# A change to a kernel

A Trainium2 kernel in raw Bass. Each change is traced through the code before it is run; then its result is given, and at the end why.

## The inputs

From the reference program:

~~~python
kernel_name = 'mk_hybrid_d2_jaxref_r8_2f9783'
~~~

The reference program's inputs, by name, type and shape:

~~~text
L0_attn_a_x: float32 [4, 512, 128]
L0_attn_a_w_qkv: float32 [128, 384]
L0_attn_a_w_proj: float32 [128, 128]
L0_attn_a_q_gamma: float32 [8]
L0_attn_a_q_beta: float32 [8]
L0_attn_a_k_gamma: float32 [8]
L0_attn_a_k_beta: float32 [8]
L0_attn_b_W_dq: float32 [128, 32]
L0_attn_b_W_uq: float32 [32, 128]
L0_attn_b_W_dkv: float32 [128, 32]
L0_attn_b_W_uk: float32 [32, 128]
L0_attn_b_W_uv: float32 [32, 128]
L0_attn_b_W_o: float32 [128, 128]
L0_ffn_Wqkv: float32 [6, 128, 3072]
L0_ffn_q_scale: float32 [6, 64]
L0_ffn_k_scale: float32 [6, 64]
L0_ffn_Wo: float32 [6, 1024, 128]
L0_ffn_ln_g: float32 [6, 128]
L0_ffn_ln_b: float32 [6, 128]
L0_ffn_W1: float32 [6, 128, 682]
L0_ffn_b1: float32 [6, 682]
L0_ffn_W2: float32 [6, 341, 128]
L0_ffn_b2: float32 [6, 128]
L1_attn_a_w_qkv: float32 [128, 384]
L1_attn_a_proj_matrix: float32 [16, 8, 32]
L1_attn_a_w_out: float32 [128, 128]
L1_attn_a_b_out: float32 [128]
L1_attn_b_w_qkv: float32 [3, 16, 8, 128]
L1_attn_b_w_o: float32 [128, 128]
L1_ffn_w_gate: int32 [384, 128]
L1_ffn_w_up: int32 [384, 128]
L1_ffn_w_down: int32 [128, 384]
~~~

## The kernel

This version passes the check below. Parts that the changes do not touch are left out, as marked.

~~~python
import numpy as np
from contextlib import ExitStack
import concourse.bass as bass
from concourse import mybir
from concourse.alu_op_type import AluOpType as ALU
F32 = mybir.dt.float32
BF16 = mybir.dt.bfloat16
I32 = mybir.dt.int32
ACT = mybir.ActivationFunctionType
AX = mybir.AxisListType
P = 128
BATCH, SEQ = 4, 512
TOK = BATCH * SEQ
EPS = 1e-5
DEPTH, HEADS, HD, WIN = 6, 16, 64, 32
INNER = HEADS * HD
QKV = 3 * INNER
FF = int(P * 4 * 2 / 3)
FF_ROWS = [min(P, FF - P * j) for j in range(3)]
TB = SEQ // P
KEYS = 2 * WIN
NEG = -1e30
SH, SD = 16, 8
SG = SH // 4
NORM_SCALE = 2.0 ** 16
AHEAD = 80
class Events:
    def __init__(self, sem, counted, name):
        self.sem, self.counted, self.name = sem, counted, name
        self.start = counted.get(name, 0)
    def at(self, n):
        return n + self.start
    def past(self, n):
        self.start += n
        self.counted[self.name] = self.counted.get(self.name, 0) + n
    def leave(self, n):
        self.counted[self.name] = self.counted.get(self.name, 0) + n
class Counts:
    def __init__(self, eng, turn, per_turn):
        self.eng, self.turn, self.per_turn, self.bases, self.ahead = eng, turn, per_turn, {}, 0
    def next(self):
        after = Counts(self.eng, self.turn, self.per_turn)
        after.bases, after.ahead = self.bases, self.ahead + 1
        return after
    def wait(self, e, n):
        k = self.per_turn[e]
        if k not in self.bases:
            base = self.turn * k
            self.bases[k] = base if isinstance(base, int) else self.eng.snap(base)
        self.eng.wait_ge(e.sem, self.bases[k] + (e.start + n + self.ahead * k))
# ... lines 51 to 83 left out
class Core:
    def __init__(self, nc, ctx, d):
# ... lines 86 to 94 left out
        self.ps = ctx.enter_context(nc.psum_tensor("ps", [P, 8, 512], F32))
        self.sems, self.counted = {}, {}
        self.arena = -(-nc.sbuf_base // 32) * 32
    def sb(self, ctx, name, shape, dt=F32):
        self.names += 1
        return ctx.enter_context(self.nc.sbuf_tensor(f"{name}_{self.names}", shape, dt))
    def events(self, *names):
        for n in names:
            if n not in self.sems:
                self.sems[n] = self.ctx.enter_context(self.nc.semaphore(n))
        got = [Events(self.sems[n], self.counted, n) for n in names]
        return got[0] if len(got) == 1 else got
    def region(self, start, size):
        at = [start]
        def place(name, shape, dt=F32):
            bytes_ = int(np.prod(shape[1:])) * (2 if dt == BF16 else 4)
            self.names += 1
            tile = self.nc.alloc_sbuf_tensor_at(f"{name}_{self.names}", shape, dt, offset=self.arena + at[0])
            at[0] += -(-bytes_ // 32) * 32
            assert at[0] <= start + size, (name, at[0] - start - size)
            return tile
        return place
EARLY, LATE = (0, 68160), (68160, 126976)
class Stage:
    def __init__(self, sync, gpsimd, tensor, scalar, vector):
        self.programs = {"sync": sync, "gpsimd": gpsimd, "tensor": tensor, "scalar": scalar, "vector": vector}
def weave(eng, name, stages, joins):
    now, taken = stages[0].programs[name](eng), 0
    for after, (start, pace) in zip(stages[1:], joins):
        for _ in range(start - taken):
            next(now)
        then, taken = after.programs[name](eng), 0
        for _ in now:
            for _ in range(pace):
                next(then)
                taken += 1
        now = then
    for _ in now:
        pass
def run(core, stages, joins=()):
    with core.nc.Block() as block:
        block.sync(lambda eng: weave(eng, "sync", stages, joins))
        block.gpsimd(lambda eng: weave(eng, "gpsimd", stages, joins))
        block.tensor(lambda eng: weave(eng, "tensor", stages, joins))
        block.scalar(lambda eng: weave(eng, "scalar", stages, joins))
        block.vector(lambda eng: weave(eng, "vector", stages, joins))
EPS_COL, LN_UP_COL = 0, 1
# ... lines 142 to 148 left out
        def _(sp):
            sp.dma_start(core.ident[:, :], d["identity"]).then_inc(loaded_id.sem, 16)
            sp.dma_start(xt[:, :, :], d["L0_attn_a_x"].rearrange("b (t p) c -> p (b t) c", p=P)).then_inc(loaded.sem, 16)
        @block.gpsimd
        def _(pool):
            pool.memset(core.mean_w[:, :], 1.0 / P).then_inc(made.sem, 1)
            pool.memset(core.small[:, EPS_COL:EPS_COL + 1], EPS).then_inc(made.sem, 1)
            pool.memset(core.small[:, LN_UP_COL:LN_UP_COL + 1], float(8.0 * np.log(2.0))).then_inc(made.sem, 1)
        @block.tensor
        def _(pe):
            pe.wait_ge(loaded_id.sem, 16)
            pe.wait_ge(loaded.sem, 16)
            for k in range(TOK // P):
                bank = k // 4 % 4
                last = pe.transpose(core.ps[:, bank, k % 4 * P:k % 4 * P + P], xt[:, k, :], core.ident[:, :])
                if k % 4 == 3:
                    last.then_inc(turned.sem, 1)
        @block.vector
        def _(dve):
            dve.wait_ge(loaded_id.sem, 16)
            dve.tensor_copy(core.ident16[:, :], core.ident[:, :])
            for b in range(BATCH):
                dve.wait_ge(turned.sem, b + 1)
                dve.tensor_copy(core.x[:, b * SEQ:(b + 1) * SEQ], core.ps[:, b, :]).then_inc(moved.sem, 1)
# ... lines 173 to 179 left out
        def _(pe):
            for k in range(TOK // P):
                last = pe.transpose(core.ps[:, k // 4, k % 4 * P:k % 4 * P + P], core.x[:, k * P:k * P + P], core.ident[:, :])
                if k % 4 == 3:
                    last.then_inc(turned.sem, 1)
        @block.vector
        def _(dve):
            for b in range(BATCH):
                dve.wait_ge(turned.sem, b + 1)
                dve.tensor_copy(yt[:, b * TB:b * TB + TB, :], core.ps[:, b, :].rearrange("p (t c) -> p t c", t=TB)).then_inc(moved.sem, 1)
        @block.sync
        def _(sp):
            for b in range(BATCH):
                sp.wait_ge(moved.sem, b + 1)
                sp.dma_start(d["out"][b].rearrange("(t p) c -> p t c", p=P), yt[:, b * TB:b * TB + TB, :]).then_inc(stored.sem, 16)
            sp.wait_ge(stored.sem, 16 * BATCH)
# ... lines 196 to 206 left out
        def _(pe):
            for b in range(BATCH):
                if add_z:
                    pe.wait_ge(added.sem, added.at(b + 1))
                pe.matmul(ps[:, b, :], core.mean_w[:, :], x[:, cols[b]], start=True, stop=True).then_inc(mean.sem, 1)
            for b in range(BATCH):
                pe.wait_ge(squared.sem, squared.at(b + 1))
                pe.matmul(ps[:, 4 + b, :], core.mean_w[:, :], q[:, cols[b]], start=True, stop=True).then_inc(var.sem, 1)
        @block.vector
        def _(dve):
            if add_z:
                for b in range(BATCH):
                    dve.tensor_tensor(x[:, cols[b]], x[:, cols[b]], z[:, cols[b]], ALU.add).then_inc(added.sem, 1)
            for b in range(BATCH):
                if add_z:
                    dve.wait_ge(added.sem, added.at(b + 1))
                dve.wait_ge(mean.sem, mean.at(b + 1))
                dve.tensor_tensor(c[:, cols[b]], x[:, cols[b]], ps[:, b, :], ALU.subtract).then_inc(centred.sem, 1)
            for b in range(BATCH):
                dve.wait_ge(rstd.sem, rstd.at(b + 1))
                dve.tensor_tensor(z[:, cols[b]], c[:, cols[b]], r[:, cols[b]], ALU.mult).then_inc(done.sem, 1)
        @block.scalar
        def _(act):
            act.preload_act_table_set("natural_log_exp_and_others")
            for b in range(BATCH):
                act.wait_ge(centred.sem, centred.at(b + 1))
                act.activation(q[:, cols[b]], c[:, cols[b]], ACT.Square).then_inc(squared.sem, 1)
            for b in range(BATCH):
                act.wait_ge(var.sem, var.at(b + 1))
                act.activation(r[:, cols[b]], ps[:, 4 + b, :], ACT.Ln, bias=core.small[:, EPS_COL:EPS_COL + 1]).then_inc(ln.sem, 1)
            for b in range(BATCH):
                act.wait_ge(ln.sem, ln.at(b + 1))
                act.activation(r[:, cols[b]], r[:, cols[b]], ACT.Exp, scale=-0.5).then_inc(rstd.sem, 1)
# ... lines 240 to 243 left out
def add_z_to_x(core):
    nc, x, z = core.nc, core.x, core.z
    with nc.Block() as block:
        @block.vector
        def _(dve):
            dve.tensor_tensor(x[:, :], x[:, :], z[:, :], ALU.add)
STEPS_A_TURN = 2 * TB
TURNS = DEPTH * BATCH
STEPS = TURNS * STEPS_A_TURN
WINDOWS = SEQ // WIN
FF_AT = [P * j for j in range(3)]
PRE = 18
LN_AT = {0: -17, 1: -14, 2: -11, 3: 4}
def local_block(core, attention):
# ... lines 258 to 263 left out
    sq_done, q_kept, ln_done, inv_done, exp_done, v_kept, band_set = ev("sq_done", "q_kept", "ln_done", "inv_done", "exp_done", "v_kept", "band_set")
# ... lines 265 to 274 left out
    LAG_TR, LAG_S, LAG_PN, LAG_AV = 1, 2, 3, 4
    N_STEPS = STEPS + 12
    PJ, TQ, TK, SB, VP, PO, FB = ps[:, 0:2, :], ps[:, 2, :], ps[:, 3, :], ps[:, 4, :], ps[:, 5, :], ps[:, 6, :], ps[:, 7, :]
    FF_LOADS_A_LAYER = 3
    def item(k, lag):
        m = k - lag
        return m if 0 <= m < STEPS else None
    def row_of(turn):
        return slice(turn % BATCH * SEQ, turn % BATCH * SEQ + SEQ)
    def ff_turn(k, at):
        turn, s = divmod(k - at, STEPS_A_TURN)
        return turn - 1 if s == 0 and 0 <= turn - 1 < TURNS else None
    early, late = core.region(*EARLY), core.region(*LATE)
# ... lines 288 to 324 left out
    def ln_batch(k, lag):
        return next((b for b, at in LN_AT.items() if at == k - lag), None)
    def ln_bank(b):
        return ps[:, attention.row_bank if b < 3 else 7, :]
    def ln_tiles(b):
        return (sq[:, 0, :], sq[:, 1, :], sq[:, 1, :]) if b < 3 else (fc[:, :], fq[:, :], fq[:, :])
    def cols_of(b):
        return slice(b * SEQ, b * SEQ + SEQ)
    def sync(sp):
        def load_ff(l):
            w2d = d["L0_ffn_W2"][l]
            sp.dma_start(w1[:, l % 2, :], d["L0_ffn_W1"][l]).then_inc(ld_ff[l % 2].sem, 16)
            sp.dma_start(w2[:, l % 2, 0:2, :], w2d[0:2 * P, :].rearrange("(k p) c -> p k c", p=P)).then_inc(ld_ff[l % 2].sem, 16)
            sp.dma_start(w2[0:FF_ROWS[2], l % 2, 2, :], w2d[2 * P:FF, :]).then_inc(ld_ff[l % 2].sem, 16)
        def load_wq(l):
            sp.dma_start(wq[l % 2][:, :], d["L0_ffn_Wqkv"][l, :, 0:2 * INNER]).then_inc(ld_wq[l % 2].sem, 16)
        def load_wvo(l):
            sp.dma_start(wvo[l % 2][:, :, :], core.wvo[l].rearrange("p (j c) -> p j c", j=4)).then_inc(ld_wvo[l % 2].sem, 16)
        for k in range(-PRE, N_STEPS):
# ... lines 344 to 348 left out
                for s, name in enumerate(("L0_ffn_q_scale", "L0_ffn_k_scale")):
                    by_half = d[name].rearrange("l (e c) -> l e c", e=2)
                    for e in range(2):
                        half = by_half[:, e, :][None, :, :].to_broadcast([P, DEPTH, HD // 2])
                        sp.dma_start(scales[:, :, 0, s, e, :], half).then_inc(ld_tables.sem, 16)
                        sp.dma_start(scales[:, :, 1, s, 1 - e, :], half).then_inc(ld_tables.sem, 16)
                sp.dma_start(bandf[:, :, :], d["band"].rearrange("p (v c) -> p v c", v=2)).then_inc(ld_tables.sem, 16)
                load_wvo(0)
            if k == 0:
                attention.all_free(sp)
                load_ff(0)
                for col, name in enumerate(("L0_ffn_ln_g", "L0_ffn_ln_b", "L0_ffn_b2")):
                    sp.dma_start(ffc[:, col, :], d[name].rearrange("l p -> p l"), allow_slow_non_contiguous=True).then_inc(ld_ffc.sem, 16)
                for half in range(2):
                    for j in range(3):
                        at = half * FF + FF_AT[j]
                        sp.dma_start(ffc[0:FF_ROWS[j], 3 + 3 * half + j, :], d["L0_ffn_b1"][:, at:at + FF_ROWS[j]].rearrange("l p -> p l"), allow_slow_non_contiguous=True).then_inc(ld_ffc.sem, 16)
            l, s = divmod(k - 2, BATCH * STEPS_A_TURN)
            l += 1
            if s == 0 and 1 <= l < DEPTH:
                if l >= 2:
                    sp.wait_ge(pj_ready.sem, pj_ready.at((l - 1) * BATCH * STEPS_A_TURN))
                load_wq(l)
                if l >= 2:
                    sp.wait_ge(vp_ready.sem, vp_ready.at((l - 1) * BATCH * WINDOWS))
                load_wvo(l)
            if s == 12 and 1 <= l < DEPTH:
                if l >= 2:
                    sp.wait_ge(w2_ready.sem, w2_ready.at((l - 1) * BATCH))
                load_ff(l)
            yield
    def gpsimd(pool):
        def shifted_row(turn):
            par = turn % 2
            col = turn % BATCH * SEQ
            pool.tensor_copy(xs[0:64, par, :], z[0:64, col:col + SEQ])
            pool.tensor_copy(xs[64:P, par, 1:SEQ], z[64:P, col:col + SEQ - 1]).then_inc(xs_done.sem, 1)
        for k in range(-PRE, N_STEPS):
            if k == -PRE:
                attention.early_free(pool)
                pool.memset(xs[:, :, 0:1], 0.0).then_inc(cleared.sem, 1)
                pool.wait_ge(cleared.sem, cleared.at(1))
            if (b := ln_batch(k, 4)) is not None and b < 2:
                pool.wait_ge(l_z.sem, l_z.at(b + 1))
                shifted_row(b)
                pool.wait_ge(xs_done.sem, xs_done.at(b + 1))
            if k == 0:
                attention.all_free(pool)
                pool.memset(kt[:, :, 0:WIN], 0.0).then_inc(cleared.sem, 1)
                pool.memset(fs[:, 0:1], 0.0).then_inc(cleared.sem, 1)
                pool.wait_ge(cleared.sem, cleared.at(3))
            m = item(k, LAG_TR)
            if m is not None:
                pool.wait_ge(rope_done.sem, rope_done.at(m + 1))
                pool.tensor_tensor(ra[:, m % 2, :, :], ra[:, m % 2, :, :], rb[:, :, :], ALU.add).then_inc(sum_done.sem, 1)
            if (a := ff_turn(k, 4)) is not None:
                pool.wait_ge(z_attn.sem, z_attn.at(a + 1))
# ... lines 406 to 420 left out
            if s == 2 and 2 <= turn + 1 < TURNS:
                if turn + 1 >= BATCH:
                    pool.wait_ge(z_ffn.sem, z_ffn.at(turn + 2 - BATCH))
                else:
                    pool.wait_ge(l_z.sem, l_z.at(turn + 2))
                pool.wait_ge(pj_ready.sem, pj_ready.at(turn * STEPS_A_TURN))
                pool.wait_ge(vp_ready.sem, vp_ready.at(turn * WINDOWS))
                pool.wait_ge(qkr_done.sem, qkr_done.at(k - LAG_TR + 1))
# ... lines 429 to 437 left out
    def tensor(pe):
        def values(n):
            turn, v = divmod(n, WINDOWS)
            l = turn // BATCH
            if n % (BATCH * WINDOWS) == 0:
                pe.wait_ge(ld_wvo[l % 2].sem, ld_wvo[l % 2].at(16 * (l // 2 + 1)))
            if n:
                pe.wait_ge(v_kept.sem, v_kept.at(n))
            for j in range(4):
                last = pe.matmul(VP[32 * j:32 * j + 32, :], xs[:, turn % 2, v * WIN:v * WIN + WIN], wvo[l % 2][:, j, :], start=True, stop=True)
            last.then_inc(vp_ready.sem, 1)
        def gate(a, j):
            l = a // BATCH
            at = FF + FF_AT[j]
            pe.matmul(FB[0:FF_ROWS[j], :], w1[:, l % 2, at:at + FF_ROWS[j]], fh[:, :], start=True, stop=True).then_inc(gate_ready.sem, 1)
        def value(a, j):
            l = a // BATCH
            at = FF_AT[j]
            pe.matmul(FB[0:FF_ROWS[j], :], w1[:, l % 2, at:at + FF_ROWS[j]], fh[:, :], start=True, stop=True).then_inc(value_ready.sem, 1)
        for k in range(-PRE, N_STEPS):
            if (b := ln_batch(k, 0)) is not None:
                attention.row_free(pe)
                attention.x_final(pe, b)
                if 1 <= b < 3:
                    pe.wait_ge(l_ln.sem, l_ln.at(b))
                pe.matmul(ln_bank(b), core.mean_w[:, :], x[:, cols_of(b)], start=True, stop=True).then_inc(l_mean.sem, 1)
            if (b := ln_batch(k, 1)) is not None:
                pe.wait_ge(l_squared.sem, l_squared.at(b + 1))
                pe.matmul(ln_bank(b), core.mean_w[:, :], ln_tiles(b)[1], start=True, stop=True).then_inc(l_var.sem, 1)
            if k == 0:
                attention.all_free(pe)
                pe.wait_ge(cleared.sem, cleared.at(3))
            if (a := ff_turn(k, 9)) is not None:
                pe.wait_ge(gate_kept.sem, gate_kept.at(3 * a + 2))
                gate(a, 2)
            if (a := ff_turn(k, 10)) is not None:
                pe.wait_ge(fm_done.sem, fm_done.at(3 * a + 1))
                value(a, 1)
            m = item(k, 0)
            if m is not None:
# ... lines 478 to 521 left out
                pe.matmul(FB, core.mean_w[:, :], fs[:, :], start=True, stop=True).then_inc(mean_ready.sem, 1)
            m = item(k, LAG_AV)
            if m is not None:
                turn, s = divmod(m, STEPS_A_TURN)
                t, up = divmod(s, 2)
                pe.wait_ge(pturned.sem, pturned.at(m + 1))
                pe.wait_ge(v_kept.sem, v_kept.at(turn * WINDOWS + 4 * t + 4))
                if s == 0 and turn:
                    pe.wait_ge(z_kept.sem, z_kept.at(turn))
                for i in range(2):
                    for half in (1, 0):
                        for w in range(TB):
                            v = TB * t + w - 1 + half
                            if v < 0:
                                continue
                            last = pe.matmul(PO[32 * w:32 * w + 32, t * P:t * P + P], pt[:, m % 2, i * TB + w, half, :], vs[:, v, 2 * up + i, :],
                                             start=up == 0 and i == 0 and half == 1, stop=up == 1 and i == 1 and half == 0, skip_group_check=True)
                last.then_inc(av_ready.sem, 1)
            if (a := ff_turn(k, 7)) is not None:
# ... lines 541 to 588 left out
    def scalar(act):
        def keep_values(n):
            turn, v = divmod(n, WINDOWS)
            act.wait_ge(vp_ready.sem, vp_ready.at(n + 1))
            if turn:
                last_use = min(2 * ((v + 1) // TB) + 1, STEPS_A_TURN - 1)
                act.wait_ge(av_ready.sem, av_ready.at((turn - 1) * STEPS_A_TURN + last_use + 1))
            act.activation(vs[:, v, :, :].rearrange("p u c -> p (u c)"), VP, ACT.Copy).then_inc(v_kept.sem, 1)
        def keep_gate(a, j):
            rows = FF_ROWS[j]
            l = a // BATCH
            act.wait_ge(bias_done.sem, bias_done.at(2 * l + 2))
            act.wait_ge(gate_ready.sem, gate_ready.at(3 * a + j + 1))
            act.activation(graw[0:rows, j, :], FB[0:rows, :], ACT.Identity, bias=ffb[0:rows, l % 2, 1, j:j + 1]).then_inc(gate_kept.sem, 1)
        for k in range(-PRE, N_STEPS):
            if (b := ln_batch(k, 0)) is not None:
                act.wait_ge(l_centred.sem, l_centred.at(b + 1))
                act.activation(ln_tiles(b)[1], ln_tiles(b)[0], ACT.Square).then_inc(l_squared.sem, 1)
            if (b := ln_batch(k, 1)) is not None:
                act.wait_ge(l_var.sem, l_var.at(b + 1))
                act.activation(ln_tiles(b)[2], ln_bank(b), ACT.Ln, bias=core.small[:, EPS_COL:EPS_COL + 1]).then_inc(l_ln.sem, 1)
                act.wait_ge(l_ln.sem, l_ln.at(b + 1))
                act.activation(ln_tiles(b)[2], ln_tiles(b)[2], ACT.Exp, scale=-0.5).then_inc(l_rstd.sem, 1)
            if k == 0:
                attention.all_free(act)
            m = item(k, 0)
            if m is not None:
                act.wait_ge(pj_ready.sem, pj_ready.at(m + 1))
                if m:
                    act.wait_ge(ss_done.sem, ss_done.at(m))
                act.activation(sq[:, :, :], PJ, ACT.Square).then_inc(sq_done.sem, 1)
            if (a := ff_turn(k, 6)) is not None:
                act.wait_ge(var_ready.sem, var_ready.at(a + 1))
                act.activation(fq[:, :], FB, ACT.Ln, bias=core.small[:, EPS_COL:EPS_COL + 1]).then_inc(fln_done.sem, 1)
# ... lines 623 to 633 left out
            if (a := ff_turn(k, 3)) is not None:
                act.wait_ge(av_ready.sem, av_ready.at((a + 1) * STEPS_A_TURN))
                if a:
                    act.wait_ge(zt_ready.sem, zt_ready.at(a))
                act.activation(zt[:, :], PO, ACT.Copy).then_inc(z_kept.sem, 1)
            m = item(k, LAG_S)
            if m is not None:
# ... lines 641 to 643 left out
                for n in range(8):
                    last = act.activation(pr[:, m % 2, n, :], SB[:, n * KEYS:n * KEYS + KEYS], ACT.Exp, bias=neg[:, m % 2, n:n + 1])
                last.then_inc(exp_done.sem, 1)
            before = m
            m = item(k, LAG_TR)
# ... lines 649 to 651 left out
            if before is not None and before + 1 < STEPS:
                kind = 0 if (before + 1) % STEPS_A_TURN < 2 else 1
                act.wait_ge(exp_done.sem, exp_done.at(before + 1))
                act.activation(SB.rearrange("p (i c) -> p i c", i=2), bandf[:, kind, None, :].to_broadcast([P, 2, TB * KEYS]), ACT.Copy).then_inc(band_set.sem, 1)
            m = item(k, 0)
# ... lines 657 to 675 left out
    def vector(dve):
        def tables(l):
            for kind in range(2):
                dve.tensor_tensor(rope[l % 2][:, kind, :, :], base[:, kind, :, :],
                                  scales[:, l, kind, :, :, :].rearrange("p s e c -> p (s e c)")[:, None, :].to_broadcast([P, TB, 2 * HD]), ALU.mult).then_inc(tables_done.sem, 1)
        def product(a, j):
            rows, l = FF_ROWS[j], a // BATCH
            dve.wait_ge(value_ready.sem, value_ready.at(3 * a + j + 1))
            dve.wait_ge(gelu_done.sem, gelu_done.at(a + 1))
            dve.scalar_tensor_tensor(fm[0:rows, j, :], FB[0:rows, :], ffb[0:rows, l % 2, 0, j:j + 1], gl[0:rows, j, :], ALU.add, ALU.mult).then_inc(fm_done.sem, 1)
        for k in range(-PRE, N_STEPS):
# ... lines 687 to 692 left out
                dve.tensor_tensor(ln_tiles(b)[0], x[:, cols_of(b)], ln_bank(b), ALU.subtract).then_inc(l_centred.sem, 1)
            if (b := ln_batch(k, 2)) is not None:
                dve.wait_ge(l_rstd.sem, l_rstd.at(b + 1))
                dve.tensor_tensor(z[:, cols_of(b)], ln_tiles(b)[0], ln_tiles(b)[2], ALU.mult).then_inc(l_z.sem, 1)
            if k == -6:
                dve.wait_ge(ld_tables.sem, ld_tables.at(16 * 11))
                dve.tensor_copy(band[:, :], bandf[:, 0, :]).then_inc(tables_done.sem, 1)
                tables(0)
            if k == 0:
                attention.all_free(dve)
            m = item(k, LAG_S)
            if m is not None:
                dve.wait_ge(s_ready.sem, s_ready.at(m + 1))
                dve.tensor_reduce(neg[:, m % 2, :], SB.rearrange("p (n c) -> p n c", c=KEYS), AX.X, ALU.max, negate=True).then_inc(max_done.sem, 1)
            m = item(k, LAG_PN)
            if m is not None:
                dve.wait_ge(den_done.sem, den_done.at(m + 1))
                if m >= 2:
                    dve.wait_ge(pn_done.sem, pn_done.at(m - 1))
# ... lines 712 to 768 left out
            if m is not None:
                dve.wait_ge(exp_done.sem, exp_done.at(m + 1))
                dve.tensor_reduce(den[:, m % 2, :], pr[:, m % 2, :, :], AX.X, ALU.add).then_inc(den_done.sem, 1)
            m = item(k, LAG_PN)
# ... lines 773 to 802 left out
    for par in range(2):
        ld_wq[par].leave(16 * DEPTH // 2)
        ld_wvo[par].leave(16 * DEPTH // 2)
        ld_ff[par].leave(16 * FF_LOADS_A_LAYER * DEPTH // 2)
    def early_free(eng):
        eng.wait_ge(vp_ready.sem, vp_ready.at(TURNS * WINDOWS))
        eng.wait_ge(rope_done.sem, rope_done.at(STEPS))
        eng.wait_ge(ss_done.sem, ss_done.at(STEPS))
        eng.wait_ge(band_set.sem, band_set.at(STEPS - 1))
    def turns_free(eng):
        eng.wait_ge(tk_ready.sem, tk_ready.at(STEPS))
    def attention_free(eng):
        eng.wait_ge(av_ready.sem, av_ready.at(STEPS))
    def z_final(eng, b):
        eng.wait_ge(z_ffn.sem, z_ffn.at(TURNS - BATCH + b + 1))
    stage = Stage(sync, gpsimd, tensor, scalar, vector)
    stage.early_free, stage.turns_free, stage.attention_free, stage.z_final = early_free, turns_free, attention_free, z_final
    return stage
def swiglu(core, first):
    nc, d, x, z, ps = core.nc, core.d, core.x, core.z, core.ps
    ld_w, floated, scaled, turned, kept = core.events("sw_ld", "sw_floated", "sw_scaled", "sw_turned", "sw_kept")
    gate_mm, up_mm, y_mm, silu_done, h_done, added = core.events("sw_gate", "sw_up", "sw_y", "sw_silu", "sw_h", "sw_added")
    T = 3
    per_turn = {gate_mm: T, up_mm: T, silu_done: T, h_done: T, y_mm: 1, added: 1}
    if first:
        size = 3 * T * P * 4
        core.sw = core.region(sum(LATE) - size, size)("sw", [P, 3, T, P])
    w = core.sw
    if first:
        with ExitStack() as ctx:
            wi = core.sb(ctx, "wi", [P, 3, T, P], I32)
            wf = core.sb(ctx, "wf", [P, 3, T, P])
            block = ctx.enter_context(nc.Block())
            @block.sync
            def _(sp):
                sp.dma_start(wi[:, 0, :, :], d["L1_ffn_w_gate"].rearrange("(t p) c -> p t c", p=P)).then_inc(ld_w.sem, 16)
                sp.dma_start(wi[:, 1, :, :], d["L1_ffn_w_up"].rearrange("(t p) c -> p t c", p=P)).then_inc(ld_w.sem, 16)
                sp.dma_start(wi[:, 2, :, :], d["L1_ffn_w_down"].rearrange("p (t c) -> p t c", c=P)).then_inc(ld_w.sem, 16)
            @block.vector
            def _(dve):
                dve.wait_ge(ld_w.sem, 48)
                dve.tensor_copy(wf[:, :, :, :], wi[:, :, :, :]).then_inc(floated.sem, 1)
                dve.wait_ge(floated.sem, 1)
                dve.tensor_scalar(wf[:, :, :, :], wf[:, :, :, :], float(np.float32(1.0 / 127.0)), None, ALU.mult).then_inc(scaled.sem, 1)
                for k in range(3):
                    dve.wait_ge(turned.sem, k + 1)
                    dve.tensor_copy(w[:, k, :, :], ps[:, k, 0:T * P].rearrange("p (t c) -> p t c", t=T)).then_inc(kept.sem, 1)
            @block.tensor
            def _(pe):
                pe.wait_ge(scaled.sem, 1)
                for k in range(3):
                    for t in range(T):
                        last = pe.transpose(ps[:, k, t * P:t * P + P], wf[:, k, t, :], core.ident[:, :])
                    last.then_inc(turned.sem, 1)
# ... lines 857 to 880 left out
        def _(act):
            act.sem_inc(silu_done.sem, AHEAD)
            act.preload_act_table(ACT.Silu)
            with act.Fori(0, BATCH) as b:
                turn = Counts(act, b, per_turn)
                for t in range(T):
                    turn.wait(gate_mm, t + 1)
                    turn.wait(h_done, t + 1 - T)
                    act.activation(sg[:, t, :], ps[:, t, :], ACT.Silu).then_inc(silu_done.sem, 1)
# ... lines 890 to 905 left out
PARTS = 3
STACK = PARTS * PARTS * SD
M_ROW = STACK
TWO_ONES = float(np.array([0x3F803F80], np.uint32).view(np.float32)[0])
def load_output_weights(core, sp, wp, w, sem):
    rows = w.rearrange("(g j c) m -> j c g m", g=SG, j=4)
    for j in range(4):
        sp.dma_start(wp[32 * j:32 * j + SD, :, :], rows[j]).then_inc(sem, 16)
ROW_ITEMS = BATCH * SH
ROW_GROUPS = BATCH * SG
def small_attention(core, kind, local=None):
# ... lines 917 to 931 left out
    NP = len(q_pieces)
    if kind == "latent":
        Q_BANKS, K_BANKS, AV_BANK, MISC_BANK, ROW_BANK = (1, 2, 3), (4, 5), 6, 7, 0
    else:
        Q_BANKS, K_BANKS, AV_BANK, MISC_BANK, ROW_BANK = (0, 1, 2), (3, 4), 5, 6, 7
    LAG = 7
    RING = 8
    TURN_VW, MAKE_VW = -25, -24
    AV_AT = {1: (0,), 2: (1,), 3: (2, 3)}
    FIRST, LAST = -SH - 11, ROW_ITEMS + LAG + 10
# ... lines 942 to 944 left out
    s_mm, mt_mm, st_mm, av_mm, sum_mm, y_mm = ev("sa_s_mm", "sa_mt_mm", "sa_st_mm", "sa_av_mm", "sa_sum_mm", "sa_y_mm")
    squared, row_ln, row_rstd, latent_kept, q_kept, k_kept, qk_squared, qk_ln, qk_rstd = ev(
        "n_squared", "n_ln", "n_rstd", "sa_latent_kept", "sa_q_kept", "sa_k_kept", "sa_qk_squared", "sa_qk_ln", "sa_qk_rstd")
    exp_done, out_kept, ln_done, recip_done = ev("sa_exp_done", "sa_out_kept", "sa_ln_done", "sa_recip_done")
    x_summed, centred, row_done, v_kept, max_done, mcut_done, out_normed, added = ev(
        "n_added", "n_centred", "n_done", "sa_v_kept", "sa_max_done", "sa_mcut_done", "sa_out_normed", "sa_added")
    qk_normed, qk_ready, cut_done = ev("sa_qk_normed", "sa_qk_ready", "sa_cut_done")
    cut_stored, ld_low, ld_high, *ld_m = ev("sa_cut_stored", "sa_ld_low", "sa_ld_high", "sa_ld_m_even", "sa_ld_m_odd")
    vw_turned, vw_made, vw_kept_act, vw_kept_dve, vw_out_act, vw_out_dve = ev(
        "vw_turned", "vw_made", "vw_kept_act", "vw_kept_dve", "vw_out_act", "vw_out_dve")
    ld_vw = ev(*(f"vw_ld_{l}" for l in range(DEPTH)))
    vw_stored = ev("vw_stored_even", "vw_stored_odd")
    loads = 2 * PARTS
    SLOT = PARTS * SD
    STACK_AT = (7, 9, 11)
    pieces = nc.dram_tensor(f"{kind}_pieces", (BATCH, PARTS, 2, P, SEQ), BF16, kind="Internal").ap()
    if kind == "norm":
        core.wvo = nc.dram_tensor("wvo_scratch", (DEPTH, P, 4 * 4 * P), F32, kind="Internal").ap()
    def layer_at(k, at):
        l, s = divmod(k - at, 2)
        return l if kind == "norm" and s == 0 and 0 <= l < DEPTH else None
    def batch_at(k, at):
        b, s = divmod(k - at, SH)
        return b + 1 if s == 0 and 0 <= b + 1 < BATCH else None
    def group_at(k, at):
        g, s = divmod(k - LAG - at, 4)
        return g if s == 0 and 0 <= g < ROW_GROUPS else None
    def head_at(k, lag):
        return k - lag if 0 <= k - lag < ROW_ITEMS else None
    def cols_of(b):
        return slice(b * SEQ, b * SEQ + SEQ)
    early, late = core.region(*EARLY), core.region(*LATE)
# ... lines 977 to 984 left out
    lat = early("lat", [32, 2, 2, SEQ]) if kind == "latent" else None
    cmask = early("cmask", [P, P], BF16)
    nm = early("nm", [P, 2, 4, TB])
    mf = early("mf", [4 * TB, P])
    m1 = early("m1", [4 * TB, P])
    gb = early("gb", [P, 4])
    va = late("va", [P, 2, TB, SH, 32])
    qs1, ks1 = late("qs", [P, SH, SEQ], BF16), late("ks", [P, SH, SEQ], BF16)
    pt = late("pt", [P, RING, width])
    rr = late("rr", [P, 2, SEQ])
    on = late("on", [P, SG, SEQ])
    rest = early if kind == "norm" else late
    mcut = rest("mcut", [4 * TB, 2, PARTS, P], BF16)
    sums = rest("sums", [P, P])
    wp = rest("wp", [P, SG, P])
    ou = rest("ou", [P, 2, SEQ])
    qs, ks = (qs0, qs1), (ks0, ks1)
    if kind == "norm":
        wv = [pt[:, 2 + l, 0:INNER] for l in range(DEPTH)]
        wo = [pt[:, 2 + l, INNER:2 * INNER].rearrange("p (k c) -> p k c", c=P) for l in range(DEPTH)]
        wvo = [pt[:, i, :].rearrange("p (j c) -> p j c", j=4) for i in range(2)]
# ... lines 1006 to 1014 left out
    if kind != "latent":
        with nc.Block() as block:
            @block.gpsimd
            def _(pool):
                pool.memset(wp[:, :, :], 0.0).then_inc(prep_pool.sem, 1)
                pool.memset(tmp[:, 3, :], 0.0).then_inc(prep_pool.sem, 1)
                pool.memset(va[:, :, :, :, :], 0.0).then_inc(prep_pool.sem, 1)
                pool.wait_ge(prep_pool.sem, prep_pool.at(3))
                pool.memset(va[:, :, :, :, SD:SD + 1], 1.0).then_inc(prep_pool.sem, 1)
# ... lines 1024 to 1043 left out
            def _(dve):
                dve.wait_ge(ld_w.sem, ld_w.at(16 * n_ld))
                if kind == "norm":
# ... lines 1047 to 1051 left out
                    dve.tensor_tensor(by_channel(w[:, 0:2, :]), by_head(tmp[:, 0:2, :]),
                                      mean[:, :, :, None].to_broadcast([P, 2, SH, SD]), ALU.subtract).then_inc(prep_dve.sem, 1)
                    dve.tensor_copy(w[:, 2, :], tmp[:, 2, :])
                    dve.tensor_scalar(gb[:, 0:2], gb[:, 0:2], scale, None, ALU.mult).then_inc(prep_dve.sem, 1)
# ... lines 1056 to 1069 left out
                def _(pe):
                    pe.wait_ge(ld_w.sem, ld_w.at(16 * n_ld))
                    for s in range(3):
                        last = pe.transpose(ps[:, 0, s * P:s * P + P], tmp[:, s, :], core.ident[:, :])
                    last.then_inc(prep_pe.sem, 1)
                    for g in range(SG):
                        pe.wait_ge(prep_dve.sem, prep_dve.at(2 + g))
                        pe.transpose(ps[:, 1, g * P:g * P + P], tmp[:, 3, :], core.ident[:, :]).then_inc(prep_pe.sem, 1)
    def sync(sp):
        def store_cut(b, p):
            sp.wait_ge(cut_done.sem, cut_done.at(5 * b + 2 * p + 1))
            sp.dma_start(pieces[b, p].rearrange("s r t -> r s t"), cut[:, p, :, :]).then_inc(cut_stored.sem, 16)
        def stack(b, s, p, heads, done):
            rows = (qs, ks)[s][b % 2][SLOT * p:SLOT * p + SLOT, heads, :]
            if s == 0:
                of_part = pieces[b, p, 0].rearrange("(c h) t -> c h t", c=SD)[:, heads, :].rearrange("c h t -> c (h t)")
                sp.dma_start(rows, of_part[:, None, :].to_broadcast([SD, PARTS, rows.shape[1] * SEQ])).then_inc(done.sem, 16)
            else:
                all_parts = pieces[b, :, 1].rearrange("e (c h) t -> c e h t", c=SD)[:, :, heads, :].rearrange("c e h t -> c e (h t)")
                sp.dma_start(rows, all_parts).then_inc(done.sem, 16)
        def maxima(g):
            b, gb_ = divmod(g, SG)
            sp.wait_ge(mcut_done.sem, mcut_done.at(6 * g + 6))
            for c in range(PARTS):
                sp.dma_start(qs[b % 2][M_ROW + c:M_ROW + c + 1, 4 * gb_:4 * gb_ + 4, :].rearrange("o h (i t) -> o (h i) t", i=TB), mcut[:, g % 2, c, :]).then_inc(ld_m[g % 2].sem, 16)
        for k in range(FIRST, LAST):
# ... lines 1096 to 1109 left out
            if (b := batch_at(k, 1)) is not None:
                for p in range(PARTS):
                    store_cut(b, p)
                if b == 0:
                    sp.wait_ge(ones_set.sem, ones_set.at(1))
                    sp.wait_ge(cut_stored.sem, cut_stored.at(16 * PARTS))
                    for heads, done in ((slice(0, SH // 2), ld_low), (slice(SH // 2, SH), ld_high)):
                        for p in range(PARTS):
                            stack(b, 0, p, heads, done)
                            stack(b, 1, p, heads, done)
            for p, at in enumerate(STACK_AT):
                if (b := batch_at(k, at)) is not None and b >= 1:
                    if p == 0:
                        sp.wait_ge(cut_stored.sem, cut_stored.at(16 * PARTS * (b + 1)))
                        if b == 1:
                            sp.wait_ge(ones_set.sem, ones_set.at(2))
                        if b >= 2:
                            sp.wait_ge(st_mm.sem, st_mm.at(NP * SH * (b - 1)))
                    stack(b, 0, p, slice(0, SH), ld_low)
                    stack(b, 1, p, slice(0, SH), ld_low)
            yield
    def gpsimd(pool):
        def set_ones(par):
            rows = ks[par][:, :, :].rearrange("r h t -> r (h t)").bitcast(F32)
            pool.memset(rows, TWO_ONES).then_inc(ones_set.sem, 1)
            pool.wait_ge(ones_set.sem, ones_set.at(par + 1))
# ... lines 1136 to 1179 left out
    def tensor(pe):
        ROW = ps[:, ROW_BANK, :]
        def values(b):
            for t in range(TB):
                if kind == "latent":
                    last = pe.matmul(ROW[:, t * P:t * P + P], lat[:, b % 2, 1, t * P:t * P + P], mean8[0:32, :], start=True, stop=True)
                else:
                    last = pe.matmul(ROW[:, t * P:t * P + P], hb[:, b % 2, t * P:t * P + P], w[:, 2, :], start=True, stop=True)
            last.then_inc(v_mm.sem, 1)
# ... lines 1189 to 1344 left out
    def scalar(act):
        ROW = ps[:, ROW_BANK, :]
# ... lines 1347 to 1389 left out
        for k in range(FIRST, LAST):
# ... lines 1391 to 1402 left out
            if (h := head_at(k, LAG)) is not None:
# ... lines 1404 to 1408 left out
                for n_, piece in enumerate(k_pieces):
# ... lines 1410 to 1412 left out
                    act.wait_ge(st_mm.sem, st_mm.at(i_ + 1))
                    act.activation(pt[:, h % RING, col:col + cols], ps[:, K_BANKS[i_ % 2], 0:cols], ACT.Exp).then_inc(exp_done.sem, 1)
            if (g := group_at(k, 10)) is not None:
                act.wait_ge(sum_mm.sem, sum_mm.at(g + 1))
# ... lines 1417 to 1432 left out
    def vector(dve):
        ROW = ps[:, ROW_BANK, :]
        def keep_values(b):
            dve.wait_ge(v_mm.sem, v_mm.at(b + 1))
            if b == 0:
                dve.wait_ge(prep_pool.sem, prep_pool.at(2 if kind == "latent" else 4))
            if b >= 2:
                dve.wait_ge(av_mm.sem, av_mm.at(SG * (b - 1)))
            dve.tensor_copy(va[:, b % 2, :, :, 0:SD], ROW.rearrange("p (t h c) -> p t h c", t=TB, h=SH)).then_inc(v_kept.sem, 1)
        for k in range(FIRST, LAST):
            if kind == "latent" and k == FIRST + 3:
# ... lines 1444 to 1462 left out
            if k % 4 == 0 and 0 <= k // 4 - 1 < ROW_GROUPS:
# ... lines 1464 to 1466 left out
                if g >= 2:
                    dve.wait_ge(ld_m[g % 2].sem, ld_m[g % 2].at(16 * PARTS * (g // 2)))
                dve.tensor_copy(mf[:, :], ps[0:4 * TB, MISC_BANK, 0:P]).then_inc(mcut_done.sem, 1)
                dve.wait_ge(mcut_done.sem, mcut_done.at(6 * g + 1))
# ... lines 1471 to 1538 left out
    for e in ld_m:
        e.leave(16 * PARTS * ROW_GROUPS // 2)
    def early_free(eng):
        eng.wait_ge(st_mm.sem, st_mm.at(NP * SH * (BATCH - 1)))
        eng.wait_ge(v_mm.sem, v_mm.at(BATCH))
        eng.wait_ge(cut_stored.sem, cut_stored.at(16 * PARTS * BATCH))
    def x_final(eng, b):
        eng.wait_ge(added.sem, added.at(b + 1))
    def row_free(eng):
        eng.wait_ge(v_kept.sem, v_kept.at(BATCH))
        if kind == "norm":
            eng.wait_ge(qk_ln.sem, qk_ln.at(2 * BATCH))
        else:
            eng.wait_ge(k_kept.sem, k_kept.at(BATCH))
    def all_free(eng):
        eng.wait_ge(added.sem, added.at(BATCH))
    stage = Stage(sync, gpsimd, tensor, scalar, vector)
    stage.early_free, stage.x_final, stage.row_free, stage.all_free, stage.row_bank = early_free, x_final, row_free, all_free, ROW_BANK
    return stage
def linear_attention(core):
    nc, d, x, z, ps = core.nc, core.d, core.x, core.z, core.ps
    ev = core.events
    ld_w, prep_pool, prep_dve = ev("la_ld_w", "la_prep_pool", "la_prep_dve")
    proj_mm, feat_mm, kv_mm, out_mm, sum_mm, y_mm = ev("la_proj_mm", "la_feat_mm", "la_kv_mm", "la_out_mm", "la_sum_mm", "la_y_mm")
    qk_kept, exp_done, out_kept, ln_done, recip_done = ev("la_qk_kept", "la_exp_done", "la_out_kept", "la_ln_done", "la_recip_done")
    row_kept, v_kept, feat_done, kv_kept, out_normed, added = ev(
        "la_row_kept", "la_v_kept", "la_feat_done", "la_kv_kept", "la_out_normed", "la_added")
    TILES = TB + SG
# ... lines 1567 to 1574 left out
    KV_BANK, SUM_BANK = 2, 3
    with ExitStack() as ctx:
# ... lines 1577 to 1597 left out
        def _(pool):
            pool.memset(wp[:, :, :], 0.0).then_inc(prep_pool.sem, 1)
            pool.memset(cols[:, 1:2], 1e-8).then_inc(prep_pool.sem, 1)
            pool.memset(va[:, :, :, :], 0.0).then_inc(prep_pool.sem, 1)
            pool.wait_ge(prep_pool.sem, prep_pool.at(3))
            pool.memset(va[:, :, :, SD:SD + 1], 1.0).then_inc(prep_pool.sem, 1)
        @block.sync
        def _(sp):
            sp.dma_start(w[:, :, :], d["L1_attn_a_w_qkv"].rearrange("p (s c) -> p s c", s=3)).then_inc(ld_w.sem, 16)
            sp.dma_start(pm[:, :], d["L1_attn_a_proj_matrix"].rearrange("h c f -> (h c) f")).then_inc(ld_w.sem, 16)
            sp.dma_start(hoc[:, :], d["head_of_channel"]).then_inc(ld_w.sem, 16)
            sp.dma_start(own[:, :], d["own_head"]).then_inc(ld_w.sem, 16)
            sp.dma_start(sums[:, :], d["sum_rows"]).then_inc(ld_w.sem, 16)
            sp.dma_start(cols[:, 0:1], d["L1_attn_a_b_out"].rearrange("(c a) -> c a", a=1)).then_inc(ld_w.sem, 16)
            sp.wait_ge(prep_pool.sem, prep_pool.at(1))
            load_output_weights(core, sp, wp, d["L1_attn_a_w_out"], ld_w.sem)
        @block.tensor
        def _(pe):
# ... lines 1616 to 1619 left out
            with pe.Fori(0, BATCH) as b:
                turn = Counts(pe, b, per_turn)
                turn.wait(row_kept, 1)
                turn.wait(out_kept, 0)
                for s in range(2):
                    last = pe.matmul(ps[:, s, :], w[:, s, :], hb[:, :], start=True, stop=True)
# ... lines 1626 to 1631 left out
                for i in range(TILES):
                    turn.wait(exp_done, i - 3)
                    if i < TB:
                        pe.matmul(ps[:, 4 + i % 4, :], qk[:, 1, i * P:i * P + P], feat_w[:, :, :].rearrange("p h f -> p (h f)"),
# ... lines 1636 to 1649 left out
                for g in range(SG + 2):
                    if g < SG:
                        turn.wait(feat_done, TB + g + 1)
                        turn.wait(out_kept, g - 1)
                        pe.matmul(ps[:, g % 2, :], kv[:, g, :], feats[:, TB + g, :], start=True, stop=True).then_inc(out_mm.sem, 1)
                    if 1 <= g < SG + 1:
                        turn.wait(out_kept, g)
                        turn.wait(ln_done, g - 1)
                        pe.matmul(ps[:, SUM_BANK, :], sums[:, :], ou[:, (g - 1) % 2, :], start=True, stop=True).then_inc(sum_mm.sem, 1)
# ... lines 1659 to 1663 left out
        def _(act):
# ... lines 1665 to 1668 left out
            with act.Fori(0, BATCH) as b:
# ... lines 1670 to 1673 left out
                for i in range(TILES):
                    turn.wait(feat_mm, i + 1)
                    turn.wait(feat_done, i - 1)
                    act.activation(fe[:, i % 2, :], ps[:, 4 + i % 4, :], ACT.Exp)
                    act.activation(fr[:, i % 2, :], ps[:, 4 + i % 4, :], ACT.Relu).then_inc(exp_done.sem, 1)
                for g in range(SG + 1):
                    if g < SG:
                        turn.wait(out_mm, g + 1)
                        turn.wait(out_normed, g - 1)
                        act.activation(ou[:, g % 2, :], ps[:, g % 2, :], ACT.Copy).then_inc(out_kept.sem, 1)
                    if g >= 1:
                        turn.wait(sum_mm, g)
# ... lines 1686 to 1689 left out
        def _(dve):
# ... lines 1691 to 1694 left out
            dve.tensor_tensor(feat_w[:, :, :], pm[:, None, :].to_broadcast([P, SH, 32]),
                              hoc[:, :, None].to_broadcast([P, SH, 32]), ALU.mult).then_inc(prep_dve.sem, 1)
            with dve.Fori(0, BATCH) as b:
                turn = Counts(dve, b, per_turn)
# ... lines 1699 to 1701 left out
                turn.wait(kv_mm, 0)
                dve.tensor_copy(va[:, :, :, 0:SD], ps[:, SUM_BANK, :].rearrange("p (t h c) -> p t h c", t=TB, h=SH)).then_inc(v_kept.sem, 1)
                for i in range(TILES):
                    turn.wait(exp_done, i + 1)
                    turn.wait(kv_mm, 0)
                    if i >= TB:
                        turn.wait(out_mm, i - TB + 1 - SG)
                    dve.scalar_tensor_tensor(feats[:, i, :], fe[:, i % 2, :], 1.0, fr[:, i % 2, :], ALU.min, ALU.add).then_inc(feat_done.sem, 1)
                turn.wait(kv_mm, 1)
                turn.wait(out_mm, 0)
# ... lines 1712 to 1721 left out
    ld_w.past(160)
    prep_pool.past(4)
    prep_dve.past(1)
_INS = ["L0_attn_a_x", "L0_attn_a_w_qkv", "L0_attn_a_w_proj", "L0_attn_a_q_gamma", "L0_attn_a_q_beta",
        "L0_attn_a_k_gamma", "L0_attn_a_k_beta", "L0_attn_b_W_dq", "L0_attn_b_W_uq", "L0_attn_b_W_dkv",
        "L0_attn_b_W_uk", "L0_attn_b_W_uv", "L0_attn_b_W_o", "L0_ffn_Wqkv", "L0_ffn_q_scale", "L0_ffn_k_scale",
        "L0_ffn_Wo", "L0_ffn_ln_g", "L0_ffn_ln_b", "L0_ffn_W1", "L0_ffn_b1", "L0_ffn_W2", "L0_ffn_b2",
        "L1_attn_a_w_qkv", "L1_attn_a_proj_matrix", "L1_attn_a_w_out", "L1_attn_a_b_out",
        "L1_attn_b_w_qkv", "L1_attn_b_w_o", "L1_ffn_w_gate", "L1_ffn_w_up", "L1_ffn_w_down"]
INTO_LOCAL = (SH + 11 + ROW_ITEMS - 1, 1)
INTO_LATENT = (PRE + STEPS, 2)
def build(nc, d):
    with ExitStack() as ctx:
        core = Core(nc, ctx, d)
        load_and_transpose(core)
        norm = small_attention(core, "norm")
        first = local_block(core, norm)
        latent = small_attention(core, "latent", first)
        second = local_block(core, latent)
        run(core, [norm, first, latent, second], [INTO_LOCAL, INTO_LATENT, INTO_LOCAL])
        normalise(core, True)
        linear_attention(core)
        normalise(core, False)
        swiglu(core, True)
        run(core, [small_attention(core, "plain")])
        normalise(core, False)
        swiglu(core, False)
        turn_and_store(core)
def kernel(**inputs):
# ... lines 1751 to 1758 left out
    for name, a in laid.items():
        arrays[f"in_{name}"] = a
        d[name] = nc.dram_tensor(f"in_{name}", a.shape, _mybir.dt.from_np(a.dtype), kind="ExternalInput").ap()
    d["out"] = nc.dram_tensor("out", (BATCH, SEQ, P), _mybir.dt.float32, kind="ExternalOutput").ap()
# ... lines 1763 to 1766 left out
~~~

## The check

Each version is built for the chip and then run in the instruction-level simulator with its race detector on. The run must end, and the outputs must be finite and agree with the reference within bounds. A version can fail by a data race, a semaphore race, a deadlock, NaN or inf, wrong values, a read of memory that it has not written, or a refusal by the build. The simulator fills memory that was never written with NaN and refuses most reads of bytes that still belong to an earlier tile.

## Change 1, to the kernel above

~~~diff
--- before.py
+++ after.py
@@ -124,8 +124,8 @@
         for _ in range(start - taken):
             next(now)
         then, taken = after.programs[name](eng), 0
-        for _ in now:
-            for _ in range(pace):
+        for n, _ in enumerate(now):
+            for _ in range(pace[min(n, len(pace) - 1)]):
                 next(then)
                 taken += 1
         now = then
@@ -355,7 +355,7 @@
                 sp.dma_start(bandf[:, :, :], d["band"].rearrange("p (v c) -> p v c", v=2)).then_inc(ld_tables.sem, 16)
                 load_wvo(0)
             if k == 0:
-                attention.all_free(sp)
+                attention.heads_free(sp)
                 load_ff(0)
                 for col, name in enumerate(("L0_ffn_ln_g", "L0_ffn_ln_b", "L0_ffn_b2")):
                     sp.dma_start(ffc[:, col, :], d[name].rearrange("l p -> p l"), allow_slow_non_contiguous=True).then_inc(ld_ffc.sem, 16)
@@ -363,9 +363,11 @@
                     for j in range(3):
                         at = half * FF + FF_AT[j]
                         sp.dma_start(ffc[0:FF_ROWS[j], 3 + 3 * half + j, :], d["L0_ffn_b1"][:, at:at + FF_ROWS[j]].rearrange("l p -> p l"), allow_slow_non_contiguous=True).then_inc(ld_ffc.sem, 16)
-            l, s = divmod(k - 2, BATCH * STEPS_A_TURN)
+            l, s = divmod(k - 6, BATCH * STEPS_A_TURN)
             l += 1
             if s == 0 and 1 <= l < DEPTH:
+                if l == 1:
+                    attention.all_free(sp)
                 if l >= 2:
                     sp.wait_ge(pj_ready.sem, pj_ready.at((l - 1) * BATCH * STEPS_A_TURN))
                 load_wq(l)
@@ -393,7 +395,7 @@
                 shifted_row(b)
                 pool.wait_ge(xs_done.sem, xs_done.at(b + 1))
             if k == 0:
-                attention.all_free(pool)
+                attention.heads_free(pool)
                 pool.memset(kt[:, :, 0:WIN], 0.0).then_inc(cleared.sem, 1)
                 pool.memset(fs[:, 0:1], 0.0).then_inc(cleared.sem, 1)
                 pool.wait_ge(cleared.sem, cleared.at(3))
@@ -465,7 +467,7 @@
                 pe.wait_ge(l_squared.sem, l_squared.at(b + 1))
                 pe.matmul(ln_bank(b), core.mean_w[:, :], ln_tiles(b)[1], start=True, stop=True).then_inc(l_var.sem, 1)
             if k == 0:
-                attention.all_free(pe)
+                attention.heads_free(pe)
                 pe.wait_ge(cleared.sem, cleared.at(3))
             if (a := ff_turn(k, 9)) is not None:
                 pe.wait_ge(gate_kept.sem, gate_kept.at(3 * a + 2))
@@ -528,6 +530,8 @@
                 pe.wait_ge(v_kept.sem, v_kept.at(turn * WINDOWS + 4 * t + 4))
                 if s == 0 and turn:
                     pe.wait_ge(z_kept.sem, z_kept.at(turn))
+                if m == 0:
+                    attention.all_free(pe)
                 for i in range(2):
                     for half in (1, 0):
                         for w in range(TB):
@@ -610,7 +614,7 @@
                 act.wait_ge(l_ln.sem, l_ln.at(b + 1))
                 act.activation(ln_tiles(b)[2], ln_tiles(b)[2], ACT.Exp, scale=-0.5).then_inc(l_rstd.sem, 1)
             if k == 0:
-                attention.all_free(act)
+                attention.heads_free(act)
             m = item(k, 0)
             if m is not None:
                 act.wait_ge(pj_ready.sem, pj_ready.at(m + 1))
@@ -699,7 +703,7 @@
                 dve.tensor_copy(band[:, :], bandf[:, 0, :]).then_inc(tables_done.sem, 1)
                 tables(0)
             if k == 0:
-                attention.all_free(dve)
+                attention.heads_free(dve)
             m = item(k, LAG_S)
             if m is not None:
                 dve.wait_ge(s_ready.sem, s_ready.at(m + 1))
@@ -955,6 +959,7 @@
     ld_vw = ev(*(f"vw_ld_{l}" for l in range(DEPTH)))
     vw_stored = ev("vw_stored_even", "vw_stored_odd")
     loads = 2 * PARTS
+    LAST_TILES = 8 * SEQ * 4 + 4 * P * 4 + P * 4 + 2 * PARTS * P * 2 + 64
     SLOT = PARTS * SD
     STACK_AT = (7, 9, 11)
     pieces = nc.dram_tensor(f"{kind}_pieces", (BATCH, PARTS, 2, P, SEQ), BF16, kind="Internal").ap()
@@ -991,9 +996,11 @@
     va = late("va", [P, 2, TB, SH, 32])
     qs1, ks1 = late("qs", [P, SH, SEQ], BF16), late("ks", [P, SH, SEQ], BF16)
     pt = late("pt", [P, RING, width])
+    rest = early
+    if kind != "norm":
+        late = rest = core.region(LATE[0] + LATE[1] - LAST_TILES, LAST_TILES)
     rr = late("rr", [P, 2, SEQ])
     on = late("on", [P, SG, SEQ])
-    rest = early if kind == "norm" else late
     mcut = rest("mcut", [4 * TB, 2, PARTS, P], BF16)
     sums = rest("sums", [P, P])
     wp = rest("wp", [P, SG, P])
@@ -1550,10 +1557,14 @@
             eng.wait_ge(qk_ln.sem, qk_ln.at(2 * BATCH))
         else:
             eng.wait_ge(k_kept.sem, k_kept.at(BATCH))
+    def heads_free(eng):
+        eng.wait_ge(av_mm.sem, av_mm.at(ROW_GROUPS))
+        eng.wait_ge(exp_done.sem, exp_done.at(NP * ROW_ITEMS))
+        eng.wait_ge(out_kept.sem, out_kept.at(ROW_GROUPS))
     def all_free(eng):
         eng.wait_ge(added.sem, added.at(BATCH))
     stage = Stage(sync, gpsimd, tensor, scalar, vector)
-    stage.early_free, stage.x_final, stage.row_free, stage.all_free, stage.row_bank = early_free, x_final, row_free, all_free, ROW_BANK
+    stage.early_free, stage.x_final, stage.row_free, stage.heads_free, stage.all_free, stage.row_bank = early_free, x_final, row_free, heads_free, all_free, ROW_BANK
     return stage
 def linear_attention(core):
     nc, d, x, z, ps = core.nc, core.d, core.x, core.z, core.ps
@@ -1728,8 +1739,8 @@
         "L0_ffn_Wo", "L0_ffn_ln_g", "L0_ffn_ln_b", "L0_ffn_W1", "L0_ffn_b1", "L0_ffn_W2", "L0_ffn_b2",
         "L1_attn_a_w_qkv", "L1_attn_a_proj_matrix", "L1_attn_a_w_out", "L1_attn_a_b_out",
         "L1_attn_b_w_qkv", "L1_attn_b_w_o", "L1_ffn_w_gate", "L1_ffn_w_up", "L1_ffn_w_down"]
-INTO_LOCAL = (SH + 11 + ROW_ITEMS - 1, 1)
-INTO_LATENT = (PRE + STEPS, 2)
+INTO_LOCAL = (SH + 11 + ROW_ITEMS - 6, (1,))
+INTO_LATENT = (PRE + STEPS, (2, 2, 3, 3, 4, 4, 4, 3, 2, 1, 2, 1))
 def build(nc, d):
     with ExitStack() as ctx:
         core = Core(nc, ctx, d)
~~~

### Trace

1. The hunks, in order.
 - `weave`: pace becomes a tuple indexed by `min(n, len(pace) - 1)`.
 - Local `sync`, k == 0: `all_free` becomes `heads_free` before `load_ff(0)` and the `ffc` loads. Layer loads move from `k - 2` to `k - 6`, with `all_free(sp)` at l == 1 (`wq`, `wvo`, `w1`, `w2`).
 - Local `gpsimd`, `tensor`, `scalar`, `vector` at k == 0: `all_free` becomes `heads_free`.
 - Local `tensor`, m == 0 at LAG_AV: `all_free(pe)` before the first write of `PO` (bank 6).
 - `small_attention`: `LAST_TILES`. `rr`, `on`, `mcut`, `sums`, `wp`, `ou` go to the top of LATE for every kind other than "norm".
 - `heads_free` waits on `av_mm`, `exp_done`, `out_kept`.
 - `INTO_LOCAL` takes a new start and `INTO_LATENT` new paces.

2. `weave` trips into local. FIRST = -16-11 = -27 and LAST = 64+7+10 = 81, so attention yields 108 times. The new start is 16+11+64-6 = 85, leaving 23 trips of pace 1. Trip 0 pairs attention k = 58 with local k = -18. Trip 18 pairs 76 with 0, and trip 22 pairs 80 with 4. Formerly 18 trips remained, ending at local k = -1. Attention steps 77 to 80 now follow local step 0 on each queue.

3. Can local k = 0 wait for something issued later on its own queue? The last exp is head 63 at k = 70. `av_mm` and `out_kept` for group 15 precede its `sum_mm`; scalar consumes that at `group_at(k, 10)`, k = 60+7+10 = 77. `out_kept`'s exact line is left out. `added` comes at k ≤ 80, and the new `all_free(pe)` sits in local k = 4, after attention k = 80 in the tensor program. The `x_final(pe, 3)` wait is also at local k = 4 (`LN_AT[3] = 4`). Vector local steps 0 to 3 need only tensor local steps up to 3 in the printed lines. No cycle shows.

4. The earlier LN steps: b = 2 runs at local k = -11, trip 7, attention k = 65. Group 11 starts at 44+7 = 51 and the largest lag is 80-67 = 13, so its `added` is issued by k = 64. `row_free` at local -17, attention 59, asks for batch-3 row work; its heads start at 48. Both are satisfiable.

5. Banks for norm under local 0 to 3: PJ 0,1; TQ 2; TK 3; SB 4; VP 5. Norm K banks 3,4 are read by the exps, which `heads_free` covers. AV bank 5 is read by the `out_kept` copies, by its name and count. MISC 6 equals PO, first written behind `all_free(pe)`. For latent, AV 6 is PO and MISC 7 is FB; bank 7 is first written by the LN of b = 3 after `x_final`. The banks of `sum_mm` and `y_mm` are in left-out lines, so this closes only as far as the printed constants go.

6. The later loads: layer 1 `wq`/`wvo` are issued at k = 6 and first used near k = 32. `load_ff(l)` moves to 32(l-1)+18, while layer l's feed-forward turn starts at 8(4l+1)+small = 32l+8 or more. For l = 1 that is 18 against 40. Later issue leaves `w2_ready.at((l-1)*BATCH)` easier to meet. `all_free(sp)` at k = 6 is after the overlap ends. These waits close.

7. INTO_LATENT: start 18+192 = 210, and local yields 18+204 = 222, leaving 12 trips. The tuple has 12 entries, summing to 2+2+3+3+4+4+4+3+2+1+2+1 = 31. With local's `taken` = 23 the plain loop takes 187 steps, and latent's `taken` = 31 leaves 85-31 = 54. The counts are consistent. Latent k = 0 is the 28th step, at trip 9, local k = 201. Local's last scores and AV steps (k ≤ 195) are issued before it. The guards inside latent's head are left out.

8. Space for the relocated tiles: rr 2·512·4 = 4096; on 4·512·4 = 8192; mcut 2·3·128·2 = 1536; sums 512; wp 2048; ou 4096. The total is 20480. LAST_TILES = 16384+2048+512+1536+64 = 20544, so the assert holds. Norm keeps its layout: va 16384, qs 16384, ks 16384, pt 8·2048·4 = 65536, rr and on 12288, exactly 126976 in all.

9. Addresses for the other kinds: LATE ends at 68160+126976 = 195136, so the new region starts at 174592.
 - rr 174592 to 178688
 - on to 186880
 - mcut to 188416
 - sums to 188928
 - wp 188928 to 190976
 - ou 190976 to 195072

 Below it lie va, qs, ks (49152) and pt, whose width for these kinds is left out. The old single region shows only that 8·width·4 ≤ 57344, so va to pt could end at 174656 at worst; the exact figure stays open.

10. What else lives at the top of LATE? `core.sw = core.region(sum(LATE) - size, size)("sw", [P, 3, T, P])` with size = 3·3·128·4 = 4608 gives 190528 to 195136. Both use the same `core.arena`. So `sw` shares 448 bytes with the tail of `wp` and 4096 bytes with all of `ou`.

11. Are the two alive together? The order in `build` is `swiglu(core, True)`, then `run(core, [small_attention(core, "plain")])`, then `normalise`, then `swiglu(core, False)`. "plain" satisfies `kind != "norm"`, so it gets the new addresses. Latent runs before `sw` is first written and does no harm; plain does not.

12. Is `sw` rebuilt for the second swiglu? The DMA loads, the scaling by 1/127, the transposes and `dve.tensor_copy(w[:, k, :, :], ...)` are all under `if first:`. With `first` False only `w = core.sw` executes. The transposed weights must therefore survive the plain attention, and the old layout allowed it: plain's tiles began at 68160 and ran on from there. At a causal-like width of 1280 they would end at 178752. At the widest fit they would reach 195136, which would have collided already in passing code, so the width is smaller.

13. What lands on `sw`: plain's preparation does `pool.memset(wp[:, :, :], 0.0)`, hitting the first 448 bytes. That is columns 0 to 111 of `w[:, 0, 0, :]`. `ou` then covers byte 448 to 4544 of each partition: the rest of gate, all of up, and down except its last 16 floats. `ou` is [P, 2, SEQ]; its producer in this kind is left out, but it holds the finite per-group attention outputs behind `out_kept`, as in `linear_attention`'s `ou`.

14. How does it surface? The blocks are sequential, so no race is needed. The bytes are written, so they are not NaN. Direct placements alias throughout this arena, so neither a refused allocation nor an ownership refusal is the natural symptom. The second swiglu multiplies by attention activations in place of gate, up and down weights, and the result is added to x and stored by `turn_and_store`.

15. Weighing: the loss of `sw` is certain on every schedule. Possible races in the new overlap (steps 5, 7) rest on unseen lines and nothing printed exposes one. The forecast is a run that ends with finite outputs far from the reference.

Verdict before the run: it gives wrong values (chance of passing: 4 in 100).

### Result

The version read memory that it had not written, or went out of bounds.

~~~text
RuntimeError: Attempt to read data for sbuf tensor sw_157_63873 (id: 162) accessed memory that's potentially conflicting with
  - wp_184_64085 (line 112, 
~~~

## Trying a fix

Step 11 found this fault. The message's `sw_157_63873` is the weight tile that `swiglu(core, False)` reads, and `wp_184_64085` is plain attention's relocated tile; the text is cut there. Only latent hands over to a local block, so plain should keep its old placement.

~~~diff
--- before.py
+++ after.py
@@ -997,6 +997,6 @@
     qs1, ks1 = late("qs", [P, SH, SEQ], BF16), late("ks", [P, SH, SEQ], BF16)
     pt = late("pt", [P, RING, width])
-    rest = early
-    if kind != "norm":
+    rest = early if kind == "norm" else late
+    if kind == "latent":
         late = rest = core.region(LATE[0] + LATE[1] - LAST_TILES, LAST_TILES)
     rr = late("rr", [P, 2, SEQ])
~~~

Plain again runs `rr` to `ou` on from `pt`, the addresses that left `sw` intact in the passing kernel. Norm and latent keep the changed layout, so both overlaps remain and no space total grows. The failing read comes after both overlaps in `build`, which suggests they ran without a stop. A wrong value in them, or a race reported only at the end, could still have been hidden. Chance of passing: 90 in 100.

The patched version passed the check.

The run confirms that plain's old placement clears the refusal and that nothing behind it fails the check; it was not run on a chip. The patch cures the fault and keeps both overlaps, giving up the new placement for plain. "Only latent hands over to a local block" is false: `run(core, [norm, first, latent, second], ...)` has norm do so too. Nor has norm a changed layout to keep: the change left its tiles where they were, and only latent keeps the new placement. Refilling `sw` in the second swiglu is another place to mend, which was not tried.

## Why change 1 failed

The rule comes from the check and the message: most reads through one tile of bytes that another tile has taken are refused. `sw` has to outlive plain attention, since its loads and copies stand under `if first:`. Before the change plain's last tiles followed `pt`. The width of `pt` for plain is left out, so that they ended below `sw` is inferred from that kernel's pass.

A chip would be harmed: by the code, the first 448 bytes of the gate weights would be `wp`'s data, and the rest of gate, all of up and all but the last 16 floats of down would lie under `ou`, giving wrong values (not run).

The trace in hindsight. Steps 10 to 13 reached the cause, and their byte counts hold on a recount. The false step is 14: "neither a refused allocation nor an ownership refusal is the natural symptom". It assumed that tiles placed by `alloc_sbuf_tensor_at` escape ownership tracking because the arena aliases throughout.

The aliasing in the passing kernel shows only that later tiles may take over bytes whose old tile is no longer read. `sw` is different: it is read through its old handle after `wp` and `ou` were written. The check as printed says that the simulator refuses most reads of bytes that still belong to an earlier tile; the message shows that here it also refused a read through the old tile of bytes that a later tile has taken. Steps 11 and 12 had already shown exactly such a read. The refusal comes at the read, before any output can be compared, so step 15 should have ranked it above wrong values.

The patched version passes with both overlaps in place, so the doubts that steps 5 and 7 left open brought no failure in this check.

To carry over. When tiles are moved to the end of a hand-placed arena, compare their byte ranges with every tile that must outlive the stage, and look for a reader that does not refill it. In this simulator most reads through the old tile after another tile has written its bytes are refused before wrong values can appear.
